# A change to a kernel

A Trainium2 kernel in raw Bass. Each change is traced through the code before it is run; then its result is given, and at the end why.

## The inputs

From the reference program:

~~~python
kernel_name = 'mk_adaln_d1_jaxref_r4_c7d84d'
~~~

The reference program's inputs, by name, type and shape:

~~~text
L0_attn_x: float32 [2, 2048, 256]
L0_attn_Wqkv: float32 [256, 256]
L0_attn_temp: float32 [16, 1]
L0_attn_Wout: float32 [256, 256]
L0_attn_bout: float32 [256]
L0_ffn_g1: float32 [256]
L0_ffn_g2: float32 [256]
L0_ffn_Wq: float32 [256, 256]
L0_ffn_Wkc: float32 [64, 256]
L0_ffn_Wvc: float32 [64, 256]
L0_ffn_Wo: float32 [256, 256]
L0_ffn_Wr: float32 [8, 256]
L0_ffn_expert_bias: float32 [8]
L0_ffn_sW1: float32 [256, 256]
L0_ffn_sW2: float32 [256, 256]
L0_ffn_sW3: float32 [256, 256]
L0_ffn_eW1: float32 [8, 256, 256]
L0_ffn_eW2: float32 [8, 256, 256]
L0_ffn_eW3: float32 [8, 256, 256]
L0_c: float32 [2, 256]
L0_wmod: float32 [256, 1536]
~~~

## The kernel

This version passes the check below. Parts that the changes do not touch are left out, as marked.

~~~python
from contextlib import ExitStack
import concourse.bass as bass
from concourse import mybir
ALU = mybir.AluOpType
ACT = mybir.ActivationFunctionType
F32 = mybir.dt.float32
F32R = mybir.dt.float32r
I32 = mybir.dt.int32
AX = mybir.AxisListType.X
P = 128
D = 256
NB = 2
NT = 16
S = 2048
NE = 8
# ... lines 16 to 70 left out
class Banks:
    def __init__(self):
        self.n, self.turn, self.count = 0, 0, {"a": 0, "v": 0}
        self.bank, self.pe, self.out, self.prev, self.held = {}, {}, {}, {}, {}
    def add(self, job, ring):
# ... lines 76 to 84 left out
def spread(todo, a, b):
    return [(a + (b - a) * i / len(todo), j) for i, j in enumerate(todo)]
def staged(n, names, *args):
    k = len(names)
    return [(name, *args, i - s) for i in range(n + k - 1) for s, name in enumerate(names) if 0 <= i - s < n]
def pairs(todo, n):
    return [tuple(todo[i:i + n]) for i in range(0, len(todo), n)]
def max_jobs(bh, qb):
    return ([("max_mm", bh, qb, i, c) for i in range(4) for c in range(4)]
# ... lines 94 to 101 stand in the diff
    return staged(NT, ("rl_scale", "rl_turn", "rl_mm"), b)
def route_jobs(b, n):
    return pairs([("choose", b)] * 20, n) + pairs([("count", b)] + [("place", b)] * 24, n)
def scatter_jobs(b):
    return [("scatter", b, i) for i in range(NT)]
def split_jobs(ex):
    return [("split_up", ex, 0), ("split_up", ex, 1), ("split_down", ex)]
def combine_jobs(b):
    return [tuple(([("gather", b * NT + i)] if i < NT else [])
                  + ([("finish", b * NT + i - NG + 1)] if i >= NG - 1 else [])) for i in range(NT + NG - 1)]
def flat(todo):
    return [x for j in todo for x in (j if isinstance(j[0], tuple) else [j])] if todo else []
def loop_order():
    slots = {(gs, part): [] for gs in range(NGS) for part in range(4)}
    maxima = []
# ... lines 117 to 129 stand in the diff
        if bh == 1:
            todo += spread(nx[:NT], 44, 92)
        if bh == 2:
            todo += spread(nx[NT:], 2, 50) + spread([("k_mm", 1, c) for c in range(4)], 54, 92)
# ... lines 134 to 140 stand in the diff
        if bh == 6:
            todo += [(30, ("load_w", NE)), (30, ("load_w", 0))] + spread(rl[18:42], 4, 92)
        if bh == 7:
            todo += spread(rl[42:], 4, 16) + spread(route_jobs(0, 2), 18, 60) + spread(scatter_jobs(0), 60, 92)
            todo += spread(split_jobs(NE), 4, 40)
        todo = sorted(todo, key=lambda x: x[0])
        for i in range(NSTEP):
            gs = bh * NSTEP + i
            for part in range(3):
                if part == 0 and gs + 1 < NGS and i == NSTEP - 1:
                    slots[gs, 3] += [j for _, j in todo]
                    todo = []
                while todo and todo[0][0] <= 3 * i + part:
                    slots[gs, part].append(todo.pop(0)[1])
    return {k: flat(v) for k, v in slots.items()}
TILES = ([(None, i) for i in range(NT)] + [(0, i) for i in range(NTI)] + [(1, i) for i in range(NTI)]
         + [(None, NT + i) for i in range(NT)])
# ... lines 158 to 164 stand in the diff
            (22, 1, route_jobs(1, 5) + scatter_jobs(1)),
            (NT + NTI + 3, 0.5, combine_jobs(0)),
            (NT + 2 * NTI + 1, 1, combine_jobs(1))]
    order, todo = {}, []
    for s in range(-2, NTL + 2):
        todo += [(n, list(made)) for at, n, made in side if at == s]
        order[s] = []
        for n, left in todo:
            for _ in range(min(int(n * (s + 1)) - int(n * s), len(left))):
                order[s].append(left.pop(0))
    order[NTL + 2] = [j for _, left in todo for j in left]
# ... lines 176 to 178 left out
        self.engine, self.had = engine, {}
    def wait_ge(self, sem, value):
        if self.had.get(sem.num, 0) < value:
            self.engine.wait_ge(sem, value)
            self.had[sem.num] = value
# ... lines 184 to 187 left out
def build(nc, I, out):
    with ExitStack() as ctx:
        _build(nc, ctx, I, out)
def _build(nc, ctx, I, out):
    named = {}
    def sem(name):
        if name not in named:
            named[name] = ctx.enter_context(nc.semaphore(name))
        return named[name]
    def sb(name, shape, dt=F32, c=None):
        return (c or ctx).enter_context(nc.sbuf_tensor(name, shape, dt))
# ... lines 199 to 210 stand in the diff
    tri = sb("tri", [P, 2, P])
    ebB = sb("ebB", [P, NE])
    pri = sb("pri", [P, NE])
    thr = sb("thr", [1, NTI])
    wr = sb("wr", [P, 2, NE])
    r_l = sb("r_l", [P, NT, NE])
    r_q = sb("r_q", [P, NT, NE])
    r_M = sb("r_M", [P, NE, NT])
    r_c = r_q[:, :, :].rearrange("p t e -> p (t e)").rearrange("p (e t) -> p e t", e=NE)
    r_e = sb("r_e", [P, 6, NE])
# ... lines 221 to 236 left out
    W = []
# ... lines 238 to 254 left out
    W.append(sb("w1", [P, 2, 2, S]))
    wT, w2T = [w[:, 0, :, :] for w in W], [w[:, 1, :, :] for w in W]
    c3 = ExitStack()
    VH = sb("VH", [P, NB * NT, 65], F32R, c=c3)
# ... lines 259 to 266 stand in the diff
    c1 = ExitStack()
    x = sb("x", [P, NB * NT, D], c=c1)
    rows = sb("rows", [P, NB, 3, D], c=c1)
    st = sb("st", [P, 4, 6], c=c1)
    mv = sb("mv", [P, NB * NT, 2], c=c1)
    sd = sb("sd", [P, NB * NT], c=c1)
    rs = sb("rs", [P, NB * NT], c=c1)
    nm = sb("nm", [P, NB * NT], c=c1)
    xn = sb("xn", [P, NXN, 4, D], c=c1)
    cT = sb("cT", [P, 2, NB], c=c1)
    sil = sb("sil", [P, 2, NB], c=c1)
# ... lines 278 to 283 stand in the diff
    wouts = sb("wouts", [P, 2, NB, D], c=c1)
    mask = sb("mask", [P, 2, 16], c=c1)
    tempB = sb("tempB", [P, 16], c=c1)
    LB = sb("LB", [P, 2, NB, 16], c=c1)
    ssq = sb("ssq", [P, 2, NB, 4], c=c1)
    n2 = sb("n2", [P, 2, NB], c=c1)
    piS = sb("piS", [P, 2, NB, 4], c=c1)
    dS = sb("dS", [P, 2, NB, 4], c=c1)
    cf = sb("cf", [P, 2, NB, 3], c=c1)
    lT = sb("lT", [16, 2, 512], c=c1)
    le = sb("le", [P, NB, NT, 16], c=c1)
    lm = sb("lm", [P, NB, NT, 3], c=c1)
    hT = X2[:, 0:8, :].rearrange("p a d -> p (a d)").rearrange("p (r c n) -> p r c n", r=2, c=2)
    silB = X2[:, 8:10, :].rearrange("p c (b n) -> p c b n", b=NB)
    gtmp = X2[:, 10:12, :]
    piE = X2[:, NT:NT + 8, :].rearrange("p (r t) d -> p r t d", r=2)
    piT = X2[:, NT + 8:2 * NT, :].rearrange("p a d -> p (a d)").rearrange("p (r c n) -> p r c n", r=2, c=2)
    junk = sb("junk", [P, 512], c=c1)
    wmod = W[1][:, :, :, :].rearrange("p a c n -> p (a c n)")[:, 0:12 * D].rearrange("p (c n) -> p c n", c=2)
    c1.close()
    QA2 = sb("QA2", [P, S], F32R, c=c3)
# ... lines 305 to 315 stand in the diff
    qaf = [q.bitcast(F32) for q in QA]
    vhf = VH[:, :, :].bitcast(F32)
    phf = PH[:, :, :].bitcast(F32)
    c3.close()
    wh = sb("wh", [P, NE, 2, 768], F32R)
    wl = sb("wl", [P, NE, 2, 768], F32R)
    xhf = xh[:, :, :, :].bitcast(F32)
    hhf = hh[:, :, :, :].bitcast(F32)
    xo = nxT[:, 1, 1024:2048].rearrange("p (s d) -> p s d", d=D)
    sx = xo[:, 0:NSX, :]
# ... lines 326 to 331 stand in the diff
    banks = Banks()
    for job in FRONT:
        banks.add(job, [0, 1, 2, 3, 4, 5, 6, 7])
    front = dict(banks.count, pe=banks.n)
    for gs in range(NGS):
        for part in (3, 0, 1, 2):
            for job in LOOP[gs, part]:
                banks.add(job, [5, 6, 7])
    loop = dict(banks.count, pe=banks.n)
    banks.turn = 0
# ... lines 342 to 344 left out
    def out_of(w, key):
        reader, value = banks.out[key]
        w.wait_ge(sem("act_out" if reader == "a" else "dve_out"), value)
    def pe_of(w, key):
        w.wait_ge(sem("pe_use"), banks.pe[key])
    def front_done(w):
        w.wait_ge(sem("pe_use"), front["pe"])
        w.wait_ge(sem("act_out"), front["a"])
        w.wait_ge(sem("dve_out"), front["v"])
# ... lines 354 to 356 left out
        w.wait_ge(sem("qd"), 8)
        w.wait_ge(sem("kb"), 4)
        w.wait_ge(sem("xp"), 8)
# ... lines 360 to 368 stand in the diff
        w.wait_ge(sem("av"), 2 * NGS)
    def experts_free(w):
        w.wait_ge(sem("qk"), NGS)
    def q_free(w, bh):
        if bh < 2:
            pe_of(w, ("oproj", 1, 7, 0))
# ... lines 375 to 383 left out
    def low_done(w, gs):
        w.wait_ge(sem("pl"), gs + 1)
# ... lines 386 to 395 left out
    def keys_free(w):
        w.wait_ge(sem("qk"), 4 * NSTEP)
        pe_of(w, ("max_mm", 3, 3, 3, 3, 0))
# ... lines 399 to 411 left out
    def xn_free(w, k):
        if 3 <= k < 11:
            pe_of(w, ("turn", k - 3, 1))
        elif k >= 11:
            w.wait_ge(sem("ssq2"), k - 10)
    block = ctx.enter_context(nc.Block())
    @block.sync
    def _(sp):
        w = Once(sp)
        def load_x(g):
# ... lines 422 to 440 stand in the diff
            k = order.index(ex) + 2
            if k < len(order):
                load_w(order[k])
        def fetch(s):
# ... lines 445 to 454 left out
            sp.dma_start(xg[:, q, :], xbuf[g][i * P:i * P + P, :]).then_inc(sem(f"d_xg{q}"), 16)
        def gather(n):
# ... lines 457 to 463 left out
            sp.dma_start(xo[:, s, :], tokens(x1d, b)[:, i, :]).then_inc(sem(f"d_xo{s}"), 16)
        def finish(n):
            b, i = n // NT, n % NT
            added(w, n)
            sp.dma_start(tokens(out, b)[:, i, :], X2[:, n, :]).then_inc(sem("d_out"), 16)
        sp.dma_start(ident[:, :], I["ident"]).then_inc(sem("d_ident"), 16)
        sp.dma_start(cT[:, :, :], I["cT"].rearrange("(c p) b -> p c b", p=P)).then_inc(sem("d_c"), 16)
        load_x(0)
        wms = I["wmod"].rearrange("(c p) n -> p c n", p=P)
        sp.dma_start(wmod[:, :, 0:512], wms[:, :, 0:512]).then_inc(sem("d_wm0"), 16)
        load_x(1)
        load_x(2)
        sp.dma_start(wmod[:, :, 512:1536], wms[:, :, 512:1536]).then_inc(sem("d_wm1"), 16)
# ... lines 477 to 482 left out
        sp.dma_start(woa[:, :, :], I["woA"]).then_inc(sem("d_woa"), 16)
        w.wait_ge(sem("zero"), 1)
        for b in range(NB):
            zv = xbuf[b].rearrange("(n p a) d -> n p a d", p=P, a=3)
            for n in range(NTI // 3):
                sp.dma_start(zv[n], bc(zero, 3, 1)).then_inc(sem("d_zero"), 16)
        for gs in range(NGS):
# ... lines 490 to 498 left out
    def _(act):
        w = Once(act)
        def silu():
            w.wait_ge(sem("d_c"), 16)
            act.activation(sc[:, :, :], cT[:, :, :], ACT.Exp, scale=-1.0).then_inc(sem("sil_e"), 1)
# ... lines 504 to 518 left out
        def project(g):
            b, cols = g // 4, slice(g % 4 * 512, g % 4 * 512 + 512)
# ... lines 521 to 529 left out
        def logits(b, g):
# ... lines 531 to 534 left out
            act.activation(lT[:, r, :], PS[0:16, k, :], ACT.Copy).then_inc(sem("act_out"), 1)
        def turn_logits(b, g):
            ts = slice(4 * g, 4 * g + 4)
            out_of(w, ("turn_logits", b, g, 0))
            act.activation(le[:, b, ts, :], le[:, b, ts, :], ACT.Exp).then_inc(sem("le"), 1)
        def spread_pi(b, g):
# ... lines 541 to 544 left out
            act.activation(piE[:, r, :, :].rearrange("p t (h d) -> p (t h) d", d=16),
                           bc(le[:, b, 4 * g:4 * g + 4, :].rearrange("p t h -> p (t h)"), 16, 2),
                           ACT.Copy).then_inc(sem("pi_e"), 1)
# ... lines 548 to 575 left out
        def nx_turn(b, i):
# ... lines 577 to 579 left out
            act.activation(nxT[:, :, i * P:i * P + P], PS[:, k, 0:256].rearrange("p (c n) -> p c n", c=2),
                           ACT.Copy).then_inc(sem("act_out"), 1)
        def k_mm(b, c):
            k, cols = banks.bank["k_mm", b, c, 0], slice(c * 512, c * 512 + 512)
            pe_of(w, ("k_mm", b, c, 0))
            k_free(w, b)
            act.activation(KA[b][:, cols], PS[:, k, :], ACT.Copy).then_inc(sem("ka"), 1)
        def v_mm(b, c):
# ... lines 588 to 590 left out
            act.activation(VH[:, n:n + 4, 0:64], PS[:, k, 0:256].rearrange("p (t d) -> p t d", d=64),
                           ACT.Copy).then_inc(sem("vh"), 1)
        def q_mm(b, pair, c):
# ... lines 594 to 597 left out
            act.activation(qst[:, :], PS[:, k, :], ACT.Copy).then_inc(sem("act_out"), 1)
        def q_hi(b, pair, c):
            cols = slice(c * 512, c * 512 + 512)
            out_of(w, ("q_mm", b, pair, c, 0))
            for j in range(2):
                bh, r = 4 * b + 2 * pair + j, slice(64 * j, 64 * j + 64)
                q_free(w, bh)
                act.activation(QA[bh % 3][r, cols], qst[r, :], ACT.Copy).then_inc(sem("qh"), 1)
        def exp(gs):
            bk = 2 * (gs % 2)
# ... lines 608 to 633 stand in the diff
            act.activation(nx[:, 0, :], X2[:, n, :], ACT.Square, accum_out=ssq2[:, n:n + 1]).then_inc(sem("norm"), 1)
        def norm_root(b):
            ts = slice(b * NT, b * NT + NT)
            w.wait_ge(sem("norm"), NT * (b + 1))
            w.wait_ge(sem("nx"), NT * (b + 1))
            act.activation(rs2[:, ts], ssq2[:, ts], ACT.Sqrt, bias=eps[:, 1:2], scale=1.0 / D).then_inc(sem("norm_r"), 1)
        def rl_turn(b, i):
            k = banks.bank["rl_turn", b, i, 0]
            pe_of(w, ("rl_turn", b, i, 0))
# ... lines 643 to 647 left out
            act.activation(xT[:, i % 2, :, :], PS[:, k, 0:256].rearrange("p (c n) -> p c n", c=2),
                           ACT.Copy).then_inc(sem("act_out"), 1)
        def chooser(b):
            for step in range(20):
                if step == 2:
                    w.wait_ge(sem("r_sub"), b + 1)
                    act.activation(r_q[:, :, :], r_l[:, :, :], ACT.Exp).then_inc(sem("r_exp"), 1)
                if step == 17:
                    w.wait_ge(sem("r_gap"), b + 1)
                    act.activation(rm[:, 5, :], rm[:, 5, :], ACT.Exp).then_inc(sem("r_gexp"), 1)
# ... lines 658 to 669 left out
        def split_down(ex):
            k = order.index(ex)
            hi = wsh if ex == NE else wh[:, ex, :, :]
            act.activation(hi[:, :, 512:768], wst[:, k % 2, :, 512:768], ACT.Copy).then_inc(sem("w_hi"), 1)
        def fetch(s):
# ... lines 675 to 681 left out
            act.activation(xg[:, s % NXG, :], X2[:, i, :], ACT.Copy, scale=rs2[:, i:i + 1]).then_inc(sem("xg"), 1)
        def split_x(s):
# ... lines 684 to 687 left out
            act.activation(xh[:, s % 3, :, :], PS[:, 0, 0:256].rearrange("p (c n) -> p c n", c=2),
                           ACT.Copy).then_inc(sem("xh"), 1)
# ... lines 690 to 694 left out
        def split_h(s):
# ... lines 696 to 698 left out
            act.activation(hh[:, s % 3, :, :], PS[:, 1, 0:256].rearrange("p (c n) -> p c n", c=2),
                           ACT.Copy).then_inc(sem("hh"), 1)
        def down(s):
# ... lines 702 to 708 left out
            act.activation(yo[:, r, :], PS[:, 5 + s % 2, 0:256], ACT.Copy).then_inc(sem("yo"), 1)
# ... lines 710 to 713 left out
        act.dma_start(wr[:, :, :], I["wrT"].rearrange("(c p) n -> p c n", p=P)).then_inc(sem("d_wr"), 16)
        act.dma_start(ebB[:, :], I["ebias"].unsqueeze(0).to_broadcast([P, NE])).then_inc(sem("d_eb"), 16)
        act.dma_start(pri[:, :], I["pri"].unsqueeze(0).to_broadcast([P, NE])).then_inc(sem("d_pri"), 16)
# ... lines 717 to 720 left out
        act.dma_start(tempB[:, :], I["temp"].rearrange("h o -> o h").to_broadcast([P, 16])).then_inc(sem("d_tp"), 16)
        act.dma_start(wout[:, :, :], I["woutT"].rearrange("(c p) n -> p c n", p=P)).then_inc(sem("d_wo"), 16)
        act.dma_start(boutB[:, :], I["bout"].unsqueeze(0).to_broadcast([P, D])).then_inc(sem("d_bo"), 16)
# ... lines 724 to 733 left out
        for gs in range(NGS):
# ... lines 735 to 759 left out
    def _(dve):
        w = Once(dve)
        own = sem("dve_own")
        made = [0]
        def mark(ins):
            ins.then_inc(own, 1)
            made[0] += 1
        def silu():
# ... lines 768 to 772 left out
            dve.tensor_tensor(sil[:, :, :], sc[:, :, :], cT[:, :, :], ALU.mult).then_inc(sem("sil"), 1)
            w.wait_ge(sem("sil"), 1)
            dve.tensor_copy(silB[:, :, :, :], bc(sil[:, :, :], P, 3)).then_inc(sem("sil_b"), 1)
        def mod_cols():
# ... lines 777 to 780 left out
            dve.tensor_scalar_add(modc[:, 1, :, :], pm[:, 1, :, :], 1.0).then_inc(sem("dve_out"), 1)
# ... lines 782 to 786 left out
        def mod_rows(b, n):
            k = banks.bank["mod_rows", b, n, 0]
            pe_of(w, ("mod_rows", b, n, 0))
            if n == 0:
# ... lines 791 to 793 left out
                dve.tensor_copy(rows[:, b, 1, :], PS[:, k, D:512]).then_inc(sem("dve_out"), 1)
                w.wait_ge(sem("d_bo"), 16)
                w.wait_ge(own, made[0])
                dve.tensor_tensor(gab[:, b, :], rows[:, b, 0, :], boutB[:, :], ALU.mult).then_inc(sem("gab"), 1)
            else:
                dve.tensor_scalar_add(rows[:, b, 2, :], PS[:, k, 0:D], 1.0)
                away(PS[:, k, D:512]).then_inc(sem("dve_out"), 1)
                out_of(w, ("mod_rows", b, n, 0))
                dve.scalar_tensor_tensor(gb[:, b, :], gtmp[:, 0, :], -1.0, gtmp[:, 1, :], ALU.add,
                                         ALU.mult).then_inc(sem("rows"), 1)
# ... lines 804 to 828 left out
        def project(g):
            b, cols = g // 4, slice(g % 4 * 512, g % 4 * 512 + 512)
            for oc in range(2):
# ... lines 832 to 837 left out
                dve.tensor_copy(wT[b][:, oc, cols], PS[:, k, :]).then_inc(sem("wcopy" if oc else "dve_out"), 1)
# ... lines 839 to 861 left out
        def turn_logits(b, g):
            k, ts = banks.bank["turn_logits", b, g, 0], slice(4 * g, 4 * g + 4)
            pl = PS[:, k, 0:64].rearrange("p (t h) -> p t h", h=16)
# ... lines 865 to 867 left out
            dve.tensor_tensor(le[:, b, ts, :], pl, bc(lm[:, b, ts, 0], 16, 2), ALU.subtract).then_inc(sem("dve_out"), 1)
        def softmax(b, g):
# ... lines 870 to 875 left out
            dve.tensor_tensor(le[:, b, ts, :], le[:, b, ts, :], bc(lm[:, b, ts, 2], 16, 2),
                              ALU.mult).then_inc(sem("pi"), 1)
        def dots(b, g):
            r, cols = g % 2, slice(g * 512, g * 512 + 512)
# ... lines 880 to 886 left out
        def fold(b):
# ... lines 888 to 890 left out
            w.wait_ge(sem("rows"), 2)
# ... lines 892 to 910 left out
        def oproj(b, i):
# ... lines 912 to 914 left out
            dve.tensor_tensor(x[:, n:n + 2, :], PS[:, k, :].rearrange("p (t d) -> p t d", d=D), x[:, n:n + 2, :],
                              ALU.add).then_inc(sem("dve_out"), 1)
        def norm2(g):
# ... lines 918 to 921 left out
            dve.scalar_tensor_tensor(nm[:, ts], mv[:, ts, 0], -1.0, rs[:, ts], ALU.mult, ALU.mult).then_inc(sem("nm"), 1)
        def shift2(g):
            b, q = g // 4, (8 + g) % NXN
            w.wait_ge(sem("xn2"), g + 1)
            dve.tensor_tensor(xn[:, q, :, :], xn[:, q, :, :], bc(rows[:, b, 2, :], 4, 1), ALU.mult).then_inc(sem("sh2"), 1)
        def rsqrt2(g):
            ts = slice(4 * g, 4 * g + 4)
            w.wait_ge(sem("sq2"), g + 1)
            dve.reciprocal(rs2[:, ts], rs2[:, ts]).then_inc(sem("h2"), 1)
        def nx_scale(b, i):
# ... lines 932 to 934 left out
            dve.tensor_scalar(nx[:, n % NNX, :], X2[:, n, :], rs2[:, n:n + 1], None, ALU.mult).then_inc(sem("nx"), 1)
        def k_mm(b, c):
            k, cols = banks.bank["k_mm", b, c, 0], slice(c * 512, c * 512 + 512)
            w.wait_ge(sem("ka"), 4 * b + c + 1)
            dve.tensor_tensor(KA[b][64:128, cols], PS[64:128, k, :], KA[b][64:128, cols].bitcast(F32),
                              ALU.subtract).then_inc(sem("dve_out"), 1)
        def v_mm(b, c):
            k, n = banks.bank["v_mm", b, c, 0], b * NT + 4 * c
            w.wait_ge(sem("vh"), 4 * b + c + 1)
            dve.tensor_tensor(VL[:, n:n + 4, 0:64], PS[:, k, 0:256].rearrange("p (t d) -> p t d", d=64),
                              vhf[:, n:n + 4, 0:64], ALU.subtract).then_inc(sem("dve_out"), 1)
        def q_lo(b, pair, c):
            cols, n = slice(c * 512, c * 512 + 512), 4 * (2 * b + pair) + c
            for j in range(2):
# ... lines 949 to 951 left out
                dve.tensor_tensor(QB[bh % 3][0:64, cols], qst[r, :], qaf[bh % 3][r, cols],
                                  ALU.subtract).then_inc(sem("ql"), 1)
        def max_mm(bh, qb, i, c):
            k = banks.bank["max_mm", bh, qb, i, c, 0]
            pe_of(w, ("max_mm", bh, qb, i, c, 0))
            dve.tensor_reduce(mx[:, qb % 2, i, c:c + 1], PS[:, k, :], AX, ALU.max).then_inc(sem("dve_out"), 1)
        def max_row(bh, qb):
# ... lines 959 to 986 stand in the diff
            dve.reciprocal(rs2[:, ts], rs2[:, ts]).then_inc(sem("rs"), 1)
        def rl_scale(b, i):
            n = b * NT + i
            w.wait_ge(sem("rs"), b + 1)
            nx_free(w, NB * NT + n)
            dve.tensor_scalar(nx[:, (NB * NT + n) % NNX, :], X2[:, n, :], rs2[:, n:n + 1], None,
                              ALU.mult).then_inc(sem("nx"), 1)
        def rl_mm(b, i):
            k = banks.bank["rl_mm", b, i, 0]
# ... lines 996 to 999 left out
            dve.tensor_tensor(r_l[:, i, :], PS[:, k, 0:NE], ebB[:, :], ALU.add).then_inc(sem("dve_out"), 1)
        def b8(ap):
            return bc(ap, NE, 2)
        def chooser(b):
# ... lines 1004 to 1007 left out
            dve.tensor_tensor(r_l[:, :, :], r_l[:, :, :], b8(rm[:, 0, :]), ALU.subtract).then_inc(sem("r_sub"), 1)
# ... lines 1009 to 1040 left out
            dve.tensor_tensor(r_M[:, :, :], oh1[:, :, :].rearrange("p t e -> p e t"),
                              oh2[:, :, :].rearrange("p t e -> p e t"), ALU.add).then_inc(sem("r_M"), 1)
            dve.tensor_tensor(rm[:, 5, :], rm[:, 3, :], rm[:, 2, :], ALU.subtract).then_inc(sem("r_gap"), 1)
# ... lines 1044 to 1051 left out
            dve.tensor_tensor(gate[:, b, 1, :], rm[:, 5, :], gate[:, b, 0, :], ALU.mult).then_inc(sem("gate"), 1)
            yield
        def count(b):
            k = banks.bank["count", b, 0]
            pe_of(w, ("count", b, 0))
            dve.tensor_copy(r_pt[:, :, :, :].rearrange("p a e t -> p (a e t)"), PS[:, k, 0:256]).then_inc(sem("dve_out"), 1)
        def placer(b):
# ... lines 1059 to 1116 left out
            dve.tensor_scalar(texp[:, b, :], r_v[:, :], float(NE - 1), None, ALU.min).then_inc(sem("texp"), 1)
# ... lines 1118 to 1123 left out
        def scatter(b, i):
# ... lines 1125 to 1129 left out
            dve.tensor_scalar(sx[:, r, :], X2[:, n, :], rs2[:, n:n + 1], None, ALU.mult).then_inc(sem("sx"), 1)
        def split_up(ex, dc):
# ... lines 1132 to 1135 left out
            dve.scalar_tensor_tensor(lo[:, dc, 0:512], wst[:, k % 2, dc, 0:512], g2c[:, dc:dc + 1],
                                     hi[:, dc, 0:512].bitcast(F32), ALU.mult, ALU.subtract).then_inc(sem("w_lo"), 1)
        def split_down(ex):
# ... lines 1139 to 1141 left out
            dve.tensor_tensor(lo[:, :, 512:768], wst[:, k % 2, :, 512:768], hi[:, :, 512:768].bitcast(F32),
                              ALU.subtract).then_inc(sem("w_lo"), 1)
        def split_x(s):
# ... lines 1145 to 1148 left out
            dve.tensor_tensor(xl[:, s % 3, :, :], PS[:, 0, 0:256].rearrange("p (c n) -> p c n", c=2), xhf[:, s % 3, :, :],
                              ALU.subtract).then_inc(sem("xl"), 1)
        def up(s):
# ... lines 1152 to 1154 left out
            dve.tensor_tensor(hg[:, s % 2, :], PS[:, 3 + s % 2, 256:512], sg[:, s % 2, :], ALU.mult).then_inc(sem("hg"), 1)
        def split_h(s):
# ... lines 1157 to 1159 left out
            dve.tensor_tensor(hl[:, s % 3, :, :], PS[:, 1, 0:256].rearrange("p (c n) -> p c n", c=2), hhf[:, s % 3, :, :],
                              ALU.subtract).then_inc(sem("hl"), 1)
        def down(s):
# ... lines 1163 to 1168 left out
            dve.tensor_tensor(X2[:, i, :], PS[:, 5 + s % 2, 0:256], X2[:, i, :], ALU.add).then_inc(sem("ys"), 1)
        def finish(n):
            b, i, s = n // NT, n % NT, n % NG
            w.wait_ge(sem(f"d_pair{s}"), 32 * (n // NG + 1))
            w.wait_ge(sem("gate"), b + 1)
            w.wait_ge(sem("ys"), shared_done(n))
            mark(dve.scalar_tensor_tensor(X2[:, n, :], y12[:, s, 0, :], gate[:, b, 0, i:i + 1], X2[:, n, :], ALU.mult, ALU.add))
            w.wait_ge(own, made[0])
# ... lines 1177 to 1183 stand in the diff
                dve.tensor_tensor(X2[:, n, :], X2[:, n, :], xo[:, s, :], ALU.add).then_inc(sem("add_v"), 1)
        dve.memset(eps[:, 0:1], EPS_LN)
        dve.memset(eps[:, 1:2], EPS_RMS).then_inc(sem("eps"), 1)
        w.wait_ge(sem("d_wr"), 16)
        w.wait_ge(sem("d_g2"), 16)
        for dc in range(2):
            ins = dve.tensor_scalar(wr[:, dc, :], wr[:, dc, :], g2c[:, dc:dc + 1], None, ALU.mult)
        ins.then_inc(sem("wr"), 1)
        work = {"silu": silu, "mod_cols": mod_cols, "mod_rows": mod_rows, "stats": stats, "norm1": norm1,
                "project": project, "fold_g1": fold_g1, "scales": scales, "turn_logits": turn_logits,
                "softmax": softmax, "dots": dots, "fold": fold, "oproj": oproj, "norm2": norm2, "shift2": shift2,
                "rsqrt2": rsqrt2, "nx_scale": nx_scale, "k_mm": k_mm, "v_mm": v_mm, "q_lo": q_lo, "max_mm": max_mm,
                "max_row": max_row, "max_turn": max_turn, "proj": proj, "norm_root": norm_root,
                "rl_scale": rl_scale, "rl_mm": rl_mm, "choose": choose, "count": count, "place": place,
                "scatter": scatter, "split_up": split_up, "split_down": split_down, "finish": finish}
        run(work, FRONT)
        for gs in range(NGS):
            run(work, LOOP[gs, 3])
            run(work, LOOP[gs, 0])
            low(gs)
# ... lines 1204 to 1217 left out
    def _(pool):
        w = Once(pool)
        had = []
        def after_last(name):
            if had:
                w.wait_ge(sem(had[-1]), had.count(had[-1]))
            had.append(name)
        def add_bias(g):
# ... lines 1226 to 1229 left out
            pool.tensor_tensor(x[:, 4 * g:4 * g + 4, :], x[:, 4 * g:4 * g + 4, :], bc(gab[:, b, :], 4, 1),
                               ALU.add).then_inc(sem("xp"), 1)
        def dots(b, g):
            r, cols = g % 2, slice(g * 512, g * 512 + 512)
            for oc in range(2):
# ... lines 1235 to 1238 left out
                pool.tensor_tensor(wT[b][:, oc, cols], wT[b][:, oc, cols], piT[:, r, oc, :],
                                   ALU.mult).then_inc(sem("dotg"), 1)
        def shift2(g):
            b, q, ts = g // 4, (8 + g) % NXN, slice(4 * g, 4 * g + 4)
            w.wait_ge(sem("sh2"), g + 1)
            w.wait_ge(sem("rows"), 2)
# ... lines 1245 to 1250 left out
            pool.tensor_tensor(X2[:, ts, :], xn[:, q, :, :], bc(rows[:, b, 1, :], 4, 1), ALU.add).then_inc(sem("x2"), 1)
# ... lines 1252 to 1255 left out
        def k_mm(b, c):
            cols = slice(c * 512, c * 512 + 512)
            w.wait_ge(sem("ka"), 4 * b + c + 1)
            k_free(w, b)
            after_last("kb")
            pool.tensor_copy(KB[b][0:64, cols], KA[b][0:64, cols]).then_inc(sem("kb"), 1)
        def q_hi(b, pair, c):
            cols, n = slice(c * 512, c * 512 + 512), 4 * (2 * b + pair) + c
            for j in range(2):
                bh, r, o = 4 * b + 2 * pair + j, slice(64 * j, 64 * j + 64), slice(64 - 64 * j, 128 - 64 * j)
                w.wait_ge(sem("qh"), 2 * n + j + 1)
# ... lines 1267 to 1272 stand in the diff
            w.wait_ge(sem("slot"), 2 * b + 2)
            w.wait_ge(sem("d_zero"), 16 * 26)
            for j in range(2):
                pool.indirect_dma_start(
                    out=xbuf[b], out_offset=bass.IndirectOffsetOnAxis(ap=slot[:, b, j, i:i + 1], axis=0),
                    in_=sx[:, r, :], in_offset=None).then_inc(sem(f"d_sx{r}"), 16)
        def gather(n):
# ... lines 1280 to 1289 left out
        def finish(n):
            if added_by_pool(n):
                s = n % NG
                w.wait_ge(sem("gated"), n + 1)
                w.wait_ge(sem(f"d_xo{s}"), 16 * (n // NG + 1))
                after_last("add_g")
                pool.tensor_tensor(X2[:, n, :], X2[:, n, :], xo[:, s, :], ALU.add).then_inc(sem("add_g"), 1)
        after_last("zero")
        pool.memset(zero, 0.0).then_inc(sem("zero"), 1)
        after_last("ones")
        pool.memset(VH[:, :, 64:65].bitcast(F32), 1.0).then_inc(sem("ones"), 1)
# ... lines 1301 to 1307 stand in the diff
            for part in range(3):
                if part == 0:
                    run(work, LOOP[gs, 3])
                run(work, LOOP[gs, part])
        for s in range(-2, NTL + 3):
            run(work, TAIL[s])
    @block.tensor
    def _(pe):
        w = Once(pe)
        regs = {}
        def bank(*key):
            if banks.prev[key]:
                reader, value = banks.prev[key]
                w.wait_ge(sem("act_out" if reader == "a" else "dve_out"), value)
            return banks.bank[key]
# ... lines 1323 to 1422 left out
        def max_mm(bh, qb, i, c):
            b = bh // 4
            q_dup(bh, qb)
            out_of(w, ("k_mm", b, c, 0))
            k = bank("max_mm", bh, qb, i, c, 0)
            q0 = (4 * qb + i) * P
            pe.matmul(PS[:, k, :], QA[bh % 3][:, q0:q0 + P], KA[b][:, c * 512:c * 512 + 512], start=True,
                      stop=True).then_inc(sem("pe_use"), 1)
        def max_turn(bh, qb):
# ... lines 1432 to 1450 stand in the diff
            w.wait_ge(sem("kb"), 4 * b + kp // 2 + 1)
            w.wait_ge(sem("neg"), b + 1)
            if gs >= 2:
                w.wait_ge(sem("pt"), gs - 1)
            for n in range(2):
                k0 = (2 * kp + n) * P
                pe.matmul(PS[:, bk + n, :], KA[b][:, k0:k0 + P], QA[qs][:, qcols], start=True, stop=False)
            for n in range(2):
                k0 = (2 * kp + n) * P
                mm = pe.matmul(PS[:, bk + n, :], KB[b][0:65, k0:k0 + P], QB[qs][0:65, qcols], start=False, stop=True)
            mm.then_inc(sem("qk"), 1)
        def av(gs, n):
# ... lines 1463 to 1469 stand in the diff
            out_of(w, ("v_mm", b, kp // 2, 0))
            if first and gs:
# ... lines 1472 to 1478 stand in the diff
            k = bank("rl_turn", b, i, 0)
            for dc in range(2):
                mm = pe.transpose(PS[:, k, dc * P:dc * P + P], nx[:, n % NNX, dc * P:dc * P + P], ident[:, :])
            mm.then_inc(sem("pe_use"), 1)
        def rl_mm(b, i):
            w.wait_ge(sem("wr"), 1)
            out_of(w, ("rl_turn", b, i, 0))
# ... lines 1486 to 1511 left out
        def up(s):
            ex, k, r, n = regs.get(s), 3 + s % 2, s % 3, 0
            w.wait_ge(sem("xl"), s + 1)
            w.wait_ge(sem("w_lo"), 3 if TILES[s][0] is None else 3 * (NE + 1))
# ... lines 1516 to 1533 left out
        def down(s):
            ex, k, r, n = regs.get(s), 5 + s % 2, s % 3, 0
# ... lines 1536 to 1554 left out
        for gs in range(NGS):
# ... lines 1556 to 1562 left out
        for gs in range(NGS - 2, NGS):
# ... lines 1564 to 1568 left out
        w.wait_ge(sem("dve_out"), loop["v"])
# ... lines 1570 to 1580 left out
def kernel(**inputs):
    import numpy as np
    import concourse.bacc as bacc
    from concourse.bass_utils import run_bass_kernel_spmd
    a = {k: np.asarray(v) for k, v in inputs.items()}
    def tr(w):
# ... lines 1587 to 1595 stand in the diff
        wexp[NE, :, i * D:i * D + D] = tr(a["L0_ffn_" + s])
    wk = tr(a["L0_ffn_Wkc"])
    arrays = {
        "x": a["L0_attn_x"], "cT": tr(a["L0_c"]), "wmod": a["L0_wmod"],
# ... lines 1600 to 1606 stand in the diff
        "pri": np.arange(NE, 0, -1).astype(np.float32),
    }
    nc = bacc.Bacc("TRN2", target_bir_lowering=False, num_devices=1)
    I, feeds = {}, {}
    for n, v in arrays.items():
        v = np.ascontiguousarray(v)
        feeds["in_" + n] = v
        I[n] = nc.dram_tensor("in_" + n, v.shape, mybir.dt.from_np(v.dtype), kind="ExternalInput").ap()
    out = nc.dram_tensor("out_0", (NB, S, D), F32, kind="ExternalOutput").ap()
# ... lines 1616 to 1618 left out
~~~

## The check

Each version is built for the chip and then run in the instruction-level simulator with its race detector on. The run must end, and the outputs must be finite and agree with the reference within bounds. A version can fail by a data race, a semaphore race, a deadlock, NaN or inf, wrong values, a read of memory that it has not written, or a refusal by the build. The simulator fills memory that was never written with NaN and refuses most reads of bytes that still belong to an earlier tile.

## Change 1, to the kernel above

~~~diff
--- before.py
+++ after.py
@@ -94,8 +94,8 @@
             + [("max_row", bh, qb), ("rest",), ("rest",), ("max_turn", bh, qb)])
 def q_jobs(b, pair):
     return [(n, b, pair, c) for c in range(4) for n in ("q_mm", "q_hi", "q_lo")]
-def proj_jobs(bh, qb):
-    return [("proj", bh, 4 * qb + i) for i in range(4)]
+def proj_jobs(pair, qb):
+    return [("proj", pair, 4 * qb + i) for i in range(4)]
 def norm_jobs(b):
     return [("norm", b, i) for i in range(NT)] + [("norm_root", b)]
 def rlog_jobs(b):
@@ -117,13 +117,18 @@
     for n in range(1, 32):
         maxima += spread(max_jobs(n // 4, n % 4), 24 * (n - 1) - 8, 24 * (n - 1) + 15)
     maxima = [x for x in maxima if x[1] not in FRONT]
+    projections = []
+    for pair in range(4):
+        for qb in range(4):
+            at = 192 * pair + 96 + 24 * qb + 31
+            projections += spread(proj_jobs(pair, qb), at, at + 84 if pair < 3 else at + 24 if qb < 2 else 767.9)
     for bh in range(8):
         todo = [(max(at - 96 * bh, 0), j) for at, j in maxima if at < 96 * bh + 96]
         maxima = maxima[len(todo):]
-        for qb in range(3):
-            todo += spread(proj_jobs(bh, qb), 24 * qb + 31, min(24 * qb + 54, 95))
+        todo += [(24 * qb + 27, ("o_norm", bh, qb)) for qb in range(3)]
         if bh > 0:
-            todo += spread(proj_jobs(bh - 1, 3), 7, 30)
+            todo += [(3, ("o_norm", bh - 1, 3))]
+        todo += [(at - 96 * bh, j) for at, j in projections if 96 * bh <= at < 96 * bh + 96]
         if bh in (1, 3, 5):
             todo += spread(q_jobs((bh + 1) // 4, (bh + 1) // 2 % 2), 0, 40)
         nx = staged(NT, ("nx_scale", "nx_turn"), 1)
@@ -134,7 +139,7 @@
         if bh == 3:
             todo += spread([("v_mm", 1, c) for c in range(4)], 20, 80)
         if bh == 4:
-            todo += spread(norm_jobs(0), 62, 92)
+            todo += spread(norm_jobs(0), 78, 95)
         rl = rlog_jobs(0)
         if bh == 5:
             todo += spread(rl[:18], 30, 92)
@@ -158,7 +163,7 @@
 NTL = len(TILES)
 def tail_order():
     norm = norm_jobs(1)
-    last = [x for j, p in enumerate(proj_jobs(7, 3)) for x in (norm[j], p)] + norm[4:]
+    last = [("o_norm", 7, 3)] + [x for j, p in enumerate(proj_jobs(3, 3)) for x in (norm[j], p)] + norm[4:]
     side = [(-2, 9, last),
             (2, 2, [j for ex in range(NE) for j in split_jobs(ex)]),
             (2, 2.5, rlog_jobs(1)),
@@ -199,12 +204,13 @@
     PS = ctx.enter_context(nc.psum_tensor("PS", [P, 8, 512], F32))
     ident = sb("ident", [P, P])
     X2 = sb("X2", [P, NB * NT, D])
-    gb = sb("gb", [P, NB, D])
     g1c = sb("g1c", [P, 2])
     g2c = sb("g2c", [P, 2])
     eps = sb("eps", [P, 2])
     ssq2 = sb("ssq2", [P, NB * NT])
     rs2 = sb("rs2", [P, NB * NT])
+    gbd = nc.dram_tensor("gb_scratch", [P, NB, D], F32, kind="Internal").ap()
+    zd = nc.dram_tensor("z_scratch", [1, 512], F32, kind="Internal").ap()
     x1d = nc.dram_tensor("x1_scratch", [NB, S, D], F32, kind="Internal").ap()
     xbuf = [nc.dram_tensor(f"xbuf{b}", [NTI * P, D], F32, kind="Internal").ap() for b in range(NB)]
     ybuf = [nc.dram_tensor(f"ybuf{b}", [NTI * P, D], F32, kind="Internal").ap() for b in range(NB)]
@@ -259,8 +265,7 @@
     VL = sb("VL", [P, NB * NT, 65], F32R, c=c3)
     mx = sb("mx", [P, 2, 4, 4], c=c3)
     m16 = sb("m16", [P, 2, 4], c=c3)
-    mT = sb("mT", [4, 2, P], F32R, c=c3)
-    rz = sb("rz", [P, 2, 1], c=c3)
+    mT = sb("mT", [4, P], F32R, c=c3)
     wk = sb("wk", [P, 2, P], c=c3)
     wv = sb("wv", [P, 2, 64], c=c3)
     wqp = sb("wqp", [P, 2, D], c=c3)
@@ -278,6 +283,7 @@
     sc = sb("sc", [P, 2, NB], c=c1)
     modc = sb("modc", [P, 2, 2, NB], c=c1)
     gab = sb("gab", [P, NB, D], c=c1)
+    gb = sb("gb", [P, NB, D], c=c1)
     boutB = sb("boutB", [P, D], c=c1)
     wqkv = sb("wqkv", [P, 2, D], c=c1)
     wout = sb("wout", [P, 2, D], c=c1)
@@ -305,11 +311,14 @@
     QB2 = sb("QB2", [P, S], F32R, c=c3)
     KA1 = sb("KA1", [P, S], F32R, c=c3)
     KB1 = sb("KB1", [P, S], F32R, c=c3)
-    PT = sb("PT", [P, 2, 1024], c=c3)
+    with ExitStack() as c:
+        PT = sb("PT", [P, 4, 1024], c=c)
+    PL = sb("PL", [P, 4, 1024], F32R, c=c3)
     PH = sb("PH", [P, 4, 1024], F32R, c=c3)
-    PL = sb("PL", [P, 3, 1024], F32R, c=c3)
-    O = sb("O", [65, 1024], c=c3)
-    woa = sb("woa", [65, 4, 257], c=c3)
+    OZ = sb("OZ", [65, 512], c=c3)
+    Z = sb("Z", [64, 512], c=c3)
+    O = sb("O", [P, S], c=c3)
+    woa = sb("woa", [P, 2, 256], c=c3)
     QA = [Q01[0][:, :], Q01[1][:, :], QA2[:, :]]
     QB = [Q01[2][:, :], Q01[3][:, :], QB2[:, :]]
     KA, KB = [KA0[:, :], KA1[:, :]], [KB0[:, :], KB1[:, :]]
@@ -326,6 +335,7 @@
     wst = nxT[:, :, :].rearrange("p c n -> p (c n)")[:, 0:4 * 768].rearrange("p (s c n) -> p s c n", s=2, c=2)
     wsh = KA0[:, 0:2 * 768].rearrange("p (c n) -> p c n", c=2)
     wsl = KB0[:, 0:2 * 768].rearrange("p (c n) -> p c n", c=2)
+    gbt = W[0][:, 1, 0, 2 * 768:2 * 768 + NB * D].rearrange("p (b d) -> p b d", b=NB)
     def tokens(ap, b):
         return ap[b].rearrange("(p t) d -> p t d", t=NT)
     LOOP, TAIL = loop_order(), tail_order()
@@ -360,9 +370,11 @@
         w.wait_ge(sem("dotg"), 16)
         w.wait_ge(sem("d_spill0"), 16)
         w.wait_ge(sem("d_spill1"), 16)
+        w.wait_ge(sem("d_gbs"), 16)
     def attention_done(w):
-        pe_of(w, ("proj", 7, NT - 1, 0))
-        out_of(w, ("proj", 7, NT - 1, 0))
+        pe_of(w, ("proj", 3, NT - 1, 0))
+        out_of(w, ("proj", 3, NT - 1, 0))
+        w.wait_ge(sem("on"), 32)
         w.wait_ge(sem("pt_h"), NGS)
         w.wait_ge(sem("o"), 32)
         w.wait_ge(sem("pl"), NGS)
@@ -422,19 +434,26 @@
             b, i = divmod(g, 4)
             sp.dma_start(x[:, 4 * g:4 * g + 4, :], tokens(I["x"], b)[:, 4 * i:4 * i + 4, :]).then_inc(sem(f"d_x{g}"), 16)
         def spill(b):
+            if b == 0:
+                w.wait_ge(sem("rows"), 2)
+                sp.dma_start(gbd, gb[:, :, :]).then_inc(sem("d_gbs"), 16)
             out_of(w, ("oproj", b, 7, 0))
             sp.dma_start(tokens(x1d, b), x[:, b * NT:b * NT + NT, :]).then_inc(sem(f"d_spill{b}"), 16)
         def max_turn(bh, qb):
-            s, qs = qb % 2, bh % 3
+            qs = bh % 3
             out_of(w, ("max_turn", bh, qb, 0))
             q_free(w, bh)
             sp.dma_start(QB[qs][64:65, qb * 512:qb * 512 + 512].bitcast(F32),
-                         mT[:, s, :].bitcast(F32)).then_inc(sem(f"d_m{s}"), 16)
+                         mT[:, :].bitcast(F32)).then_inc(sem("d_m"), 16)
         def load_w(ex):
             k = order.index(ex)
             pe_of(w, ("q_mm", 1, 1, 3, 0))
             if k >= 2:
                 w.wait_ge(sem("w_lo"), 3 * (k - 1))
+            if ex == NE:
+                keys_free(w)
+                w.wait_ge(sem("d_gbs"), 16)
+                sp.dma_start(gbt, gbd).then_inc(sem("d_gbl"), 16)
             sp.dma_start(wst[:, k % 2, :, :], I["wexp"].rearrange("e (c p) n -> e p c n", p=P)[ex]).then_inc(
                 sem(f"d_w{k % 2}"), 16)
         def split_down(ex):
@@ -608,26 +627,23 @@
             w.wait_ge(sem("qk"), gs + 1)
             if gs == 0:
                 front_done(w)
-            if gs >= 2:
-                low_done(w, gs - 2)
-            act.activation(PT[:, gs % 2, :], PS[:, bk:bk + 2, :].rearrange("p a n -> p (a n)"), ACT.Exp,
+            if gs >= 4:
+                w.wait_ge(sem("av"), 2 * (gs - 3))
+            act.activation(PT[:, gs % 4, :], PS[:, bk:bk + 2, :].rearrange("p a n -> p (a n)"), ACT.Exp,
                            scale=0.125).then_inc(sem("pt"), 1)
             w.wait_ge(sem("pt"), gs + 1)
-            if gs >= 4:
-                w.wait_ge(sem("av"), 2 * (gs - 3))
-            act.activation(PH[:, gs % 4, :], PT[:, gs % 2, :], ACT.Copy).then_inc(sem("pt_h"), 1)
+            act.activation(PH[:, gs % 4, :], PT[:, gs % 4, :], ACT.Copy).then_inc(sem("pt_h"), 1)
         def o_out(gs):
             block, kp = divmod(gs, 8)
             if kp < 7:
                 return
-            r = block % 2
             w.wait_ge(sem("av"), 2 * gs + 2)
-            if block >= 2:
-                pe_of(w, ("proj", (block - 2) // 4, 4 * ((block - 2) % 4) + 3, 0))
-            act.activation(O[:, r * 512:r * 512 + 512], PS[0:65, 4, :], ACT.Copy).then_inc(sem("o"), 1)
+            if block:
+                w.wait_ge(sem("on"), block)
+            act.activation(OZ[:, :], PS[0:65, 4, :], ACT.Copy).then_inc(sem("o"), 1)
         def norm(b, i):
             n = b * NT + i
-            out_of(w, ("proj", 4 * b + 3, i, 0))
+            out_of(w, ("proj", 2 * b + 1, i, 0))
             pe_of(w, ("rl_turn", 0, NT - 1, 0) if b else ("nx_turn", 1, NT - 1, 0))
             if n:
                 w.wait_ge(sem("norm"), n)
@@ -959,28 +975,23 @@
             out_of(w, ("max_mm", bh, qb, 3, 3, 0))
             dve.tensor_reduce(m16[:, qb % 2, :], mx[:, qb % 2, :, :], AX, ALU.max).then_inc(sem("m16"), 1)
         def max_turn(bh, qb):
-            k, earlier = banks.bank["max_turn", bh, qb, 0], 2 * bh + qb // 2
+            k, earlier = banks.bank["max_turn", bh, qb, 0], 4 * bh + qb
             pe_of(w, ("max_turn", bh, qb, 0))
             if earlier:
-                w.wait_ge(sem(f"d_m{qb % 2}"), 16 * earlier)
-            dve.tensor_copy(mT[:, qb % 2, :], PS[0:4, k, 0:P]).then_inc(sem("dve_out"), 1)
-        def proj(bh, i):
-            b, s, k = bh // 4, i % 2, banks.bank["proj", bh, i, 0]
+                w.wait_ge(sem("d_m"), 16 * earlier)
+            dve.tensor_copy(mT[:, :], PS[0:4, k, 0:P]).then_inc(sem("dve_out"), 1)
+        def proj(pair, i):
+            b, k = pair // 2, banks.bank["proj", pair, i, 0]
             n = b * NT + i
-            pe_of(w, ("proj", bh, i, 0))
-            mark(dve.reciprocal(rz[:, s, :], PS[:, k, 256:257]))
-            w.wait_ge(own, made[0])
-            if bh % 4:
-                out_of(w, ("proj", bh - 1, i, 0))
-            dve.scalar_tensor_tensor(X2[:, n, :], PS[:, k, 0:256], rz[:, s, :], X2[:, n, :], ALU.mult,
-                                     ALU.add).then_inc(sem("dve_out"), 1)
+            pe_of(w, ("proj", pair, i, 0))
+            if pair % 2:
+                out_of(w, ("proj", pair - 1, i, 0))
+            dve.tensor_tensor(X2[:, n, :], PS[:, k, 0:256], X2[:, n, :], ALU.add).then_inc(sem("dve_out"), 1)
         def low(gs):
             w.wait_ge(sem("pt_h"), gs + 1)
             if gs == 0:
                 front_done(w)
-            if gs >= 3:
-                w.wait_ge(sem("av"), 2 * (gs - 2))
-            dve.tensor_tensor(PL[:, gs % 3, :], PT[:, gs % 2, :], phf[:, gs % 4, :], ALU.subtract).then_inc(sem("pl"), 1)
+            dve.tensor_tensor(PL[:, gs % 4, :], PT[:, gs % 4, :], phf[:, gs % 4, :], ALU.subtract).then_inc(sem("pl"), 1)
         def norm_root(b):
             ts = slice(b * NT, b * NT + NT)
             w.wait_ge(sem("norm_r"), b + 1)
@@ -1177,7 +1188,8 @@
             dve.scalar_tensor_tensor(X2[:, n, :], y12[:, s, 1, :], gate[:, b, 1, i:i + 1], X2[:, n, :], ALU.mult,
                                      ALU.add).then_inc(sem("comb"), 1)
             w.wait_ge(sem("comb"), n + 1)
-            dve.tensor_tensor(X2[:, n, :], X2[:, n, :], gb[:, b, :], ALU.mult).then_inc(sem("gated"), 1)
+            w.wait_ge(sem("d_gbl"), 16)
+            dve.tensor_tensor(X2[:, n, :], X2[:, n, :], gbt[:, b, :], ALU.mult).then_inc(sem("gated"), 1)
             if not added_by_pool(n):
                 w.wait_ge(sem("gated"), n + 1)
                 w.wait_ge(sem(f"d_xo{s}"), 16 * (n // NG + 1))
@@ -1267,6 +1279,19 @@
                 q_free(w, bh)
                 after_last("qd")
                 pool.tensor_copy(QA[bh % 3][o, cols], QA[bh % 3][r, cols]).then_inc(sem("qd"), 1)
+        def o_norm(bh, qb):
+            block, v, cols = 4 * bh + qb, slice(bh % 2 * 64, bh % 2 * 64 + 64), slice(qb * 512, qb * 512 + 512)
+            w.wait_ge(sem("o"), block + 1)
+            pool.dma_start(zd, OZ[64:65, :]).then_inc(sem("d_zd"), 16)
+            w.wait_ge(sem("d_zd"), 16 * (block + 1))
+            if block:
+                w.wait_ge(sem("on"), block)
+            pool.dma_start(Z[:, :], zd.to_broadcast([64, 512])).then_inc(sem("d_z"), 16)
+            w.wait_ge(sem("d_z"), 16 * (block + 1))
+            if bh % 2 == 0 and bh:
+                pe_of(w, ("proj", bh // 2 - 1, 4 * qb + 3, 0))
+            after_last("on")
+            pool.tensor_tensor(O[v, cols], OZ[0:64, :], Z[:, :], ALU.divide).then_inc(sem("on"), 1)
         def scatter(b, i):
             n, r = b * NT + i, (b * NT + i) % NSX
             w.wait_ge(sem("sx"), n + 1)
@@ -1301,7 +1326,7 @@
         after_last("ones")
         pool.memset(VL[:, :, 64:65].bitcast(F32), 0.0).then_inc(sem("ones"), 1)
         work = {"add_bias": add_bias, "dots": dots, "shift2": shift2, "minus_one": minus_one, "k_mm": k_mm,
-                "q_hi": q_hi, "scatter": scatter, "gather": gather, "finish": finish}
+                "q_hi": q_hi, "o_norm": o_norm, "scatter": scatter, "gather": gather, "finish": finish}
         run(work, FRONT)
         minus_one(1)
         for gs in range(NGS):
@@ -1432,19 +1457,18 @@
             w.wait_ge(sem("m16"), 4 * bh + qb + 1)
             k = bank("max_turn", bh, qb, 0)
             pe.transpose(PS[0:4, k, 0:P], m16[:, qb % 2, :], ident[:, :]).then_inc(sem("pe_use"), 1)
-        def proj(bh, i):
-            qb, n = i // 4, i % 8
+        def proj(pair, i):
             w.wait_ge(sem("d_woa"), 16)
-            w.wait_ge(sem("o"), 4 * bh + qb + 1)
-            k = bank("proj", bh, i, 0)
-            pe.matmul(PS[:, k, 0:257], O[0:65, n * P:n * P + P], woa[0:65, bh % 4, :], start=True,
+            w.wait_ge(sem("on"), 8 * pair + 4 + i // 4 + 1)
+            k = bank("proj", pair, i, 0)
+            pe.matmul(PS[:, k, 0:256], O[:, i * P:i * P + P], woa[:, pair % 2, :], start=True,
                       stop=True).then_inc(sem("pe_use"), 1)
         def qk(gs):
             bh, i = divmod(gs, NSTEP)
             b, qs = bh // 4, bh % 3
             qb, kp = divmod(i, 8)
             bk, qcols = 2 * (gs % 2), slice(qb * 512, qb * 512 + 512)
-            w.wait_ge(sem(f"d_m{qb % 2}"), 16 * (2 * bh + qb // 2 + 1))
+            w.wait_ge(sem("d_m"), 16 * (4 * bh + qb + 1))
             q_dup(bh, qb)
             w.wait_ge(sem("ql"), 8 * (bh // 2) + 2 * qb + bh % 2 + 1)
             out_of(w, ("k_mm", b, kp // 2, 0))
@@ -1463,7 +1487,7 @@
             bh, i = divmod(gs, NSTEP)
             b = bh // 4
             qb, kp = divmod(i, 8)
-            h, r, t, c = gs % 4, gs % 3, b * NT + 2 * kp + n, slice(n * 512, n * 512 + 512)
+            h, t, c = gs % 4, b * NT + 2 * kp + n, slice(n * 512, n * 512 + 512)
             first, last = (kp, n) == (0, 0), (kp, n) == (7, 1)
             w.wait_ge(sem("pt_h"), gs + 1)
             low_done(w, gs)
@@ -1472,7 +1496,7 @@
                 w.wait_ge(sem("o"), gs // 8)
             pe.matmul(PS[0:65, 4, :], VH[:, t, :], PH[:, h, c], start=first, stop=False)
             pe.matmul(PS[0:65, 4, :], VL[:, t, :], PH[:, h, c], start=False, stop=False)
-            pe.matmul(PS[0:65, 4, :], VH[:, t, :], PL[:, r, c], start=False, stop=last).then_inc(sem("av"), 1)
+            pe.matmul(PS[0:65, 4, :], VH[:, t, :], PL[:, h, c], start=False, stop=last).then_inc(sem("av"), 1)
         def rl_turn(b, i):
             n = NB * NT + b * NT + i
             w.wait_ge(sem("nx"), n + 1)
@@ -1587,9 +1611,6 @@
         return np.ascontiguousarray(np.swapaxes(w, -1, -2))
     mask = np.zeros((D, 16), np.float32)
     mask[np.arange(D), np.arange(D) // 16] = 1.0
-    woa = np.zeros((65, 4, 257), np.float32)
-    woa[0:64, :, 0:256] = tr(a["L0_ffn_Wo"]).reshape(4, 64, D).transpose(1, 0, 2)
-    woa[64, :, 256] = 1.0
     wexp = np.zeros((NE + 1, D, 768), np.float32)
     for i, (e, s) in enumerate((("eW1", "sW1"), ("eW3", "sW3"), ("eW2", "sW2"))):
         wexp[:NE, :, i * D:i * D + D] = tr(a["L0_ffn_" + e])
@@ -1600,7 +1621,7 @@
         "wqkvT": tr(a["L0_attn_Wqkv"]), "woutT": tr(a["L0_attn_Wout"]), "bout": a["L0_attn_bout"],
         "temp": a["L0_attn_temp"], "g1": tr(a["L0_ffn_g1"].reshape(2, P)), "g2": tr(a["L0_ffn_g2"].reshape(2, P)),
         "wqT": tr(a["L0_ffn_Wq"]), "wkcT2": np.concatenate([wk, wk], axis=1), "wvcT": tr(a["L0_ffn_Wvc"]),
-        "woA": woa, "wrT": tr(a["L0_ffn_Wr"]), "ebias": a["L0_ffn_expert_bias"], "wexp": wexp,
+        "woA": tr(a["L0_ffn_Wo"]).reshape(2, P, D).transpose(1, 0, 2), "wrT": tr(a["L0_ffn_Wr"]), "ebias": a["L0_ffn_expert_bias"], "wexp": wexp,
         "ident": np.eye(P, dtype=np.float32),
         "tri": np.stack([np.triu(np.ones((P, P), np.float32), 1), np.ones((P, P), np.float32)], axis=1),
         "thr": (np.arange(NTI) * P).astype(np.float32).reshape(1, NTI), "mask": mask,
~~~

### Trace

1. Hunks in order.
- `proj_jobs`: keyed by head pair.
- `loop_order`: `projections` list, new `o_norm` jobs, `norm_jobs(0)` moved to 78–95.
- `tail_order`: `o_norm(7,3)` put first, then `proj_jobs(3,3)`.
- Allocation: `gb` moves into `c1`, with DRAM `gbd` and `zd`; `mT` becomes [4,128] and `rz` goes. `PT` and `PL` have 4 slots, with `PT` freed just before `PL`. `OZ`, `Z`, `O` [128,2048], `woa` [128,2,256] and `gbt` are new or reshaped.
- Waits: `d_gbs` and `on` added; `d_m` becomes one semaphore.
- ACT: `exp`, `o_out`, `norm`. DVE: `max_turn`, `proj`, `low`, `finish`. Pool: `o_norm`. PE: `proj`, `qk`, `av`. Host: `woA`.

2. Schedule. For pair 0, `at = 96+24*qb+31`, so 127, 151, 175, 199, each with four jobs 21 apart. `o_norm(1,qb)` stands at 96+27=123, 147, 171, and for qb 3 at 192+3=195. Each is 4 units before its first `proj`. For pair 3, qb 2 gives 751, 755.2, 759.5, 763.7, all inside the loop. For qb 3, `at`=775 with end 767.9 gives 775, 773.2, 771.5, 769.7. None is below 768, so none is emitted twice, and the tail supplies them. `o_norm` counts: 8×3 in the loop, 7 with `bh-1`, one in the tail, which makes 32 and agrees with `w.wait_ge(sem("on"), 32)`.

3. Can the `o_norm` chain race? Block 0: Pool waits `o`≥1, sends `OZ[64:65]` to `zd`, waits `d_zd`≥16, broadcasts to `Z`, waits `d_z`≥16, divides, increments `on` to 1. Block 1: ACT rewrites `OZ` only after `w.wait_ge(sem("on"), block)`, so both the DMA read and the divide are over. The next write of `zd` follows Pool's own `d_z` wait. `Z` is rewritten only after `on`≥block. Block 31 waits `d_zd`≥512, and only one such DMA is ever in flight. The Trainium skill says the full 16 means all data landed, and each read here waits for exactly that.

4. Overwriting `O`. Head 2 writes rows 0–63 after `pe_of(w, ("proj", bh // 2 - 1, 4 * qb + 3, 0))`. Head 3 writes rows 64–127 without that wait, but Pool passed it earlier for the same columns on head 2, and Pool issues in order after it. PE waits `on`≥8*pair+4+i//4+1: pair 0, i=0 gives 5, which is block 4 (head 1, qb 0). Pair 3, i=15 gives 32. Rows of both heads are therefore written.

5. Cycle? Block k's last `av` is gs 8k+7; the loop's epilogue `range(NGS - 2, NGS)` suggests a lag of two, so it issues at 8k+9, the gs where `o_norm` stands (27/3=9). `proj` comes at 31/3, gs 8k+10. `o_out(k+1)` waits for `on`≥k+1 about eight gs later. `o_norm(2,0)` at 219 waits for `proj(0,3)` at 190; qb 3 at 291 waits for one at 262. In bh 7 the scatter at 84 may need Pool's at 78, after `o_norm(7,2)` at 75; the `o` it needs is produced near gs 25, three gs before. The exact ACT placement of `o_out` is left out. No cycle appears in the printed lines.

6. `PT`/`PL` sharing. `PT` is 4×1024×4=16384 bytes, freed, and `PL` is the same size next, so if the allocator stacks they coincide slot by slot. Is `low` then safe? It reads `PT[gs%4]` and writes `PL[gs%4]`, same elements in place, after `pt_h`≥gs+1, so the copy to `PH` has read. `exp(4)` overwrites slot 0 after `av`≥2, meaning both `av(0,*)` are over, and those waited for `low(0)`. `exp(255)` waits for `av`≥504, i.e. gs 251. With four slots the removed `low_done(gs-2)` and `av` waits are no longer needed: `low(gs)` follows `pt_h(gs)`, which follows the `av` wait. `PH`'s wait merely moved earlier. In `av` both use `h`.

7. Front memory. `front_done` prints its first waits; the `qd`…`d_spill1` list, now with `d_gbs`, reads as its continuation, though 354–356 are left out. `exp(0)` calls it, so the first writes of `PT`, and through `o` those of `OZ`, `Z`, `O`, come after the spill of `gb`. The wait before the `woa` DMA is left out and unchanged.

8. `gb`. `spill(0)` waits `rows`≥2 (one increment per b), stores to `gbd`, increments `d_gbs`. `load_w(NE)` waits `keys_free` and `d_gbs`, then fills `gbt`; `finish` waits `d_gbl`. `gbt` takes elements 1536–2047 of `W[0][:,1,0]`, just past the 1536 that `wsh` or `wsl` uses if that plane is `KA0` or `KB0`; the definition is left out, but `keys_free` fits it. Does `rows` need anything behind `spill` on SP? `fold`, which produces the weights for `oproj`, already waits `rows`≥2, so the following wait was no weaker.

9. `mT`. For n=4*bh+qb, DVE waits `d_m`≥16n before overwriting, SP's DMA follows that copy, and `qk` waits 16(n+1). At n=1: 16; at 31: 496. DMAs never overlap, so the one semaphore is unambiguous. [4,128] to [1,512] is the earlier shape.

10. `norm(0,i)` needs `proj(1,i)`; the last is at 288+72+31+63=454, bh 4 offset 70, before 78. The tail has 22 jobs: 9, 9, 4. `norm` 0–3 need `proj(3,0..3)`, done in the loop; `norm` 12 follows `proj` 15.

11. Space. Late `c3` was 8192+16384+12288+4096+4112=45072; now 16384+16384+2048+2048+8192+2048=47104, up 2032. Persistent `gb` gives back 2048 and `mT` 512. The `c1` peak gains 2048, loses 2048 and 512. No peak grows.

12. Values and operands. `woA` reshaped (2,128,256) puts head j of a pair on rows 64j, matching `bh%2*64`. `VH` column 64 is one, so `OZ` row 64 is the sum. The matmul is [128,128] by [128,256], within a bank. Pool touches only SBUF and DRAM; its two inputs start at partition 0, and output at 64 resembles `q_hi`. The Trainium skill does not say whether `ALU.divide` runs on GpSimd.

13. Forecast. No fault was found on the printed lines. The riskiest access is `exp` overwriting the slot shared by `PT` and `PL`, closed by `w.wait_ge(sem("av"), 2 * (gs - 3))`. Residual doubt lies with the divide on Pool and the left-out layout of `W[0]`. A pass is expected.

Verdict before the run: it passes the check (chance of passing: 77 in 100).

### Result

The version was refused by the build.

~~~text
AssertionError: tensor_tensor on nc.gpsimd: divide with in0 dt.float32, in1 dt.float32 and out dt.float32 has no Pool-engine datapath: with a floating-point out the Pool engine runs only pow, or add, subtract and mult on floating-point inputs (neuron-cc: NCC_IBIR766 "the Pool engine only supports pow/add/subtract/mult for float TensorTensor", or NCC_IXCG966 / NCC_IXCG083 when in0 is a 32- or 64-bit integer); use nc.vector.tensor_tensor
  line 1229, in _build: @block.gpsimd
  line 1336, in _: run(work, LOOP[gs, part])
  line 192, in run: work[name](*args)
  line 1294, in o_norm: pool.tensor_tensor(O[v, cols], OZ[0:64, :], Z[:, :], ALU.divide).then_inc(sem("on"), 1)
~~~

## Trying a fix

Step 12 names the operation but leaves open what the message settles: line 1294, in `o_norm`, asks `nc.gpsimd` for `ALU.divide` with two float32 inputs and a float32 output, and Pool has no datapath for it. The change set this off by replacing the vector engine's `reciprocal` in `proj` with that divide. The other printed Pool `tensor_tensor` calls add or multiply. A repair that keeps the quotient in a Pool `tensor_tensor` has to supply it from pow, add, subtract or mult, the operations that the message allows there. Raising `Z` to -1 and multiplying by it does so within the same Pool job. A DVE job at that place would wait for `o`, and could hold up readers of PE's banks before the last `av`; its freedom from deadlock likely rests on left-out loop lines. The exponent needs an initialised operand, and the multiply must wait for the power.

~~~diff
--- before.py
+++ after.py
@@ -207,5 +207,5 @@
     g1c = sb("g1c", [P, 2])
     g2c = sb("g2c", [P, 2])
-    eps = sb("eps", [P, 2])
+    eps = sb("eps", [P, 3])
     ssq2 = sb("ssq2", [P, NB * NT])
     rs2 = sb("rs2", [P, NB * NT])
@@ -1195,4 +1195,5 @@
                 w.wait_ge(sem(f"d_xo{s}"), 16 * (n // NG + 1))
                 dve.tensor_tensor(X2[:, n, :], X2[:, n, :], xo[:, s, :], ALU.add).then_inc(sem("add_v"), 1)
+        dve.memset(eps[:, 2:3], -1.0)
         dve.memset(eps[:, 0:1], EPS_LN)
         dve.memset(eps[:, 1:2], EPS_RMS).then_inc(sem("eps"), 1)
@@ -1291,6 +1292,10 @@
             if bh % 2 == 0 and bh:
                 pe_of(w, ("proj", bh // 2 - 1, 4 * qb + 3, 0))
+            w.wait_ge(sem("eps"), 1)
+            z3 = Z[:, :].rearrange("p (a n) -> p a n", a=1)
+            after_last("rz")
+            pool.tensor_tensor(z3, z3, bc(eps[0:64, 2:3], 512, 2), ALU.pow).then_inc(sem("rz"), 1)
             after_last("on")
-            pool.tensor_tensor(O[v, cols], OZ[0:64, :], Z[:, :], ALU.divide).then_inc(sem("on"), 1)
+            pool.tensor_tensor(O[v, cols], OZ[0:64, :], Z[:, :], ALU.mult).then_inc(sem("on"), 1)
         def scatter(b, i):
             n, r = b * NT + i, (b * NT + i) % NSX
~~~

Both Pool operations are ones the message permits. `after_last("on")` waits for `rz`, so the multiply sees the finished power, and the next write of `Z` still waits for `on`. No wait on another engine is added except `eps`, which DVE raises once before its job lists. `eps` grows by 4 bytes per partition, and one semaphore is new. The doubt is the simulator's float pow, the broadcast operand, and faults that the refusal hid in the tensor block or at run time. Chance of passing: 75 in 100.

The patched version passed the check.

The build accepted `ALU.pow` and `ALU.mult` on Pool, and the outputs agreed with the reference; the patched version was not run on a chip. The patch cures the fault for the check. It gives up the single divide for two Pool instructions in a row, so the power precedes each product. The try's fear of a deadlock from a DVE job stayed a guess at left-out loop lines. No other printed Pool call needs mending.

## Why change 1 failed

The deciding rule comes from the message: a Pool `tensor_tensor` with a floating-point output has a datapath for pow, and for add, subtract and mult on floating-point inputs, and none for divide. Operands of `o_norm` take the default `dt=F32` of `sb`, so the rule applies. Before the change DVE did the normalisation in `proj`, by `dve.reciprocal` and a multiply, and so no Pool instruction had to divide.

On a chip. The build refuses this version, so no program exists and nothing reaches a chip.

The trace in hindsight. The trace went wrong in passing from step 12 to step 13. Step 12 reached the right operation and left it open whether Pool runs it; step 13 then forecast a pass, so an open question was treated as permission with some doubt.

The printed code gave a warning. The float `pool.tensor_tensor` calls of the passing kernel in view use `ALU.add` or `ALU.mult`, and its normalisations shown use `dve.reciprocal`, in `proj`, `rsqrt2` and `norm_root`. The divide was the one ALU operation that the change gave Pool on float operands and that no printed Pool call already used.

Step 13 also named the wrong place as riskiest, the slot shared by `PT` and `PL`. The refusal came at build time, so the first run tested none of the ordering claims. The patched version keeps that slot sharing and those waits, and it passed. Recounted, the schedule positions, the 32 `o_norm` jobs, and the 45072 and 47104 bytes stand.

To carry over. When a change moves arithmetic onto the Pool engine, check the ALU operation itself against what that engine runs for the operand types. Per the message, a `tensor_tensor` there with a floating-point output is limited to pow, or add, subtract and mult on floating-point inputs, so a division cannot stay there as a divide. The message points to `nc.vector.tensor_tensor`; the patched version stays on Pool by raising the divisor to the power -1 and multiplying, with a semaphore wait between the two.
